# A change to a kernel

A Trainium2 kernel in raw Bass. Each change is traced through the code before it is run; then its result is given, and at the end why.

## The inputs

From the reference program:

~~~python
kernel_name = 'mk_xattn_seq_d2_seqx_r4_5fe2f9'
~~~

The reference program's inputs, by name, type and shape:

~~~text
x: float32 [32, 256, 256]
ctx_1024: float32 [32, 120, 256]
L0_xattn_Wq: float32 [256, 256]
L0_xattn_bq: float32 [256]
L0_xattn_Wk: float32 [256, 256]
L0_xattn_bk: float32 [256]
L0_xattn_Wv: float32 [256, 256]
L0_xattn_bv: float32 [256]
L0_xattn_Wo: float32 [256, 256]
L0_xattn_bo: float32 [256]
L0_xattn_W1: float32 [256, 1024]
L0_xattn_b1: float32 [1024]
L0_xattn_W2: float32 [1024, 256]
L0_xattn_b2: float32 [256]
L0_xattn_ln_q_g: float32 [256]
L0_xattn_ln_q_b: float32 [256]
L0_xattn_ln_ff_g: float32 [256]
L0_xattn_ln_ff_b: float32 [256]
L1_xattn_gamma: float32 [256]
L1_xattn_beta: float32 [256]
~~~

## The kernel

This version passes the check below. Parts that the changes do not touch are left out, as marked.

~~~python
from collections import namedtuple
from contextlib import ExitStack
import concourse.bass as bass
from concourse import mybir
F32 = mybir.dt.float32
F32R = mybir.dt.float32r
ALU = mybir.AluOpType
ACT = mybir.ActivationFunctionType
AX = mybir.AxisListType
Batch = namedtuple("Batch", "four slot")
def number(b):
    return 4 * b.four + b.slot
def odd(b):
    return b.slot % 2
def turn(b):
    return 2 * b.four + b.slot // 2 + 1
def done(b, per=1, k=None):
    return per * number(b) + (per if k is None else k)
def wait(eng, sem, count):
    if not isinstance(count, int) or count > 0:
        eng.wait_ge(sem, count)
def build(nc, x, ctx, Wq, bq, Wk, bk, Wv, bv, Wo, bo, W1, b1, W2, b2,
          ln_q_g, ln_q_b, ln_ff_g, ln_ff_b, gamma, beta, out):
    P = 128
    B, LQ, D = x.shape
    LK = ctx.shape[1]
    FF = W1.shape[1]
    H = 16
    DH = D // H
    QT = LQ // P
    KD = D // P
    PAIRS = H // 2
    NU = FF // (2 * P)
    BANK = 512
    VW = 32
    KVW = D + 2
    PARTS = 3
    LN_EPS = 1e-5
    Z_EPS = 1e-6
# ... lines 40 to 42 left out
    with es:
        def sb(name, shape, dt=F32):
            return es.enter_context(nc.sbuf_tensor(name, shape, dt))
        def sem(name):
            return es.enter_context(nc.semaphore(name))
# ... lines 48 to 52 left out
        cols = sb("cols", [P, 7, KD])
# ... lines 54 to 59 left out
        bo_all, b2_all = sb("bo_all", [P, D]), sb("b2_all", [P, D])
        gamma_all, beta_all = sb("gamma_all", [P, D]), sb("beta_all", [P, D])
# ... lines 62 to 75 left out
        k_hi, k_lo = sb("k_hi", [P, KD, LK], F32R), sb("k_lo", [P, KD, LK], F32R)
        q_stack = sb("q_stack", [P, 2, PAIRS, LQ], F32R)
        k_stack = sb("k_stack", [P, 2, PAIRS, LK], F32R)
        v_aug = sb("v_aug", [LK, 2, H, VW])
# ... lines 80 to 86 left out
        cnT_hi, cnT_lo = sb("cnT_hi", [P, KD, LQ], F32R), sb("cnT_lo", [P, KD, LQ], F32R)
        k_phi = sb("k_phi", [P, 4, KD, LK])
        c_hi, c_lo = sb("c_hi", [LK, 2, KVW], F32R), sb("c_lo", [LK, 2, KVW], F32R)
        kp_hi, kp_lo = sb("kp_hi", [P, KD, LK], F32R), sb("kp_lo", [P, KD, LK], F32R)
        mix_hi, mix_lo = sb("mix_hi", [LK, LQ], F32R), sb("mix_lo", [LK, LQ], F32R)
# ... lines 92 to 98 left out
        x2, q_phi = (late[:, 2 * BANK + i * QT * D:2 * BANK + (i + 1) * QT * D].rearrange("p (t e) -> p t e", t=QT)
                     for i in range(2))
        qpT_hi, qpT_lo = sb("qpT_hi", [P, KD, LQ], F32R), sb("qpT_lo", [P, KD, LQ], F32R)
        z_den, z_inv = sb("z_den", [P, QT]), sb("z_inv", [P, QT])
        x3_tiles = sb("x3_tiles", [P, 4, QT, D])
        x3, y, yg, y_out = (x3_tiles[:, i] for i in range(4))
# ... lines 105 to 110 left out
        w2_in = late[:].rearrange("p (c n) -> p c n", n=D)
        wqkvo_in = x3_tiles[:].rearrange("p i t e -> p (i t e)").rearrange("p (i k n) -> p i k n", i=4, k=KD)
        S = es.enter_context(nc.psum_tensor("S", [P, 4, BANK], F32))
        X = es.enter_context(nc.psum_tensor("X", [P, 4, BANK], F32))
        wq_loaded, wkv_loaded, small_loaded, w2_loaded, dense_small_loaded = (
            sem(n) for n in ("wq_loaded", "wkv_loaded", "small_loaded", "w2_loaded", "dense_small_loaded"))
        gain_loaded, wo_w1_loaded, b1_loaded, rows_loaded = sem("gain_loaded"), sem("wo_w1_loaded"), sem("b1_loaded"), sem("rows_loaded")
# ... lines 118 to 128 left out
        xT_ps, cT_ps, q_ps, k_ps, kv_rows_ps, mix_ps, s_ps, maxT_ps, st_ps, pv_ps, aug_ps = (
            sem(n) for n in ("xT_ps", "cT_ps", "q_ps", "k_ps", "kv_rows_ps", "mix_ps", "s_ps", "maxT_ps", "st_ps", "pv_ps",
                             "aug_ps"))
        cnT_ps, wo_ps, hT_ps, f1_ps, f2_ps, qpT_ps, la_ps = (
            sem(n) for n in ("cnT_ps", "wo_ps", "hT_ps", "f1_ps", "f2_ps", "qpT_ps", "la_ps"))
        xT_hid, cT_hid, q_hid, k_hid, k_copied, v_copied, c_exped, mix_hid, probs_set, aug_set = (
            sem(n) for n in ("xT_hid", "cT_hid", "q_hid", "k_hid", "k_copied", "v_copied", "c_exped", "mix_hid", "probs_set",
                             "aug_set"))
        maxT_hid, cnT_hid, hT_hid, th_set, a_hid, x2_exped, qpT_hid = (
            sem(n) for n in ("maxT_hid", "cnT_hid", "hT_hid", "th_set", "a_hid", "x2_exped", "qpT_hid"))
        stat1, mv1, xn_set, xT_split, cT_split, q_split, k_split, k_phi_set, kp_hid, kp_split, mix_split = (
            sem(n) for n in ("stat1", "mv1", "xn_set", "xT_split", "cT_split", "q_split", "k_split", "k_phi_set", "kp_hid",
# ... lines 141 to 149 stand in the diff
        mean1, mean2, mean3, shift1, shift2, shift3 = (
            sem(n) for n in ("mean1", "mean2", "mean3", "shift1", "shift2", "shift3"))
        y_set, yg_set, y_out_set = (sem(n) for n in ("y_set", "yg_set", "y_out_set"))
        SMALL_COUNT, DENSE_SMALL_COUNT, FIXED_COUNT = 16 * 3, 16 * 4, 3
# ... lines 154 to 166 left out
        def is_first(b):
            return isinstance(b.four, int) and b == Batch(0, 0)
        def is_last(b):
            return b is not None and isinstance(b.four, int) and number(b) == B - 1
        def k_bank(f):
            return 2 if is_first(f) else 1
        @block.sync
        def _(sp):
            def load_x(b):
                for sem_ in (x_bo_set, xn_set):
                    wait(sp, sem_, number(b) - 1)
                sp.dma_start(xs[:, odd(b)], x[bass.ds(number(b), 1)].rearrange("b (t p) d -> p (b t) d", p=P)
                             ).then_inc(x_loaded[odd(b)], 16)
            def load_c(b):
                for sem_ in (cT_ps, c_split):
                    wait(sp, sem_, number(b) - 3)
                sp.dma_start(cs[:, b.slot], ctx[bass.ds(number(b), 1)].rearrange("b k d -> k (b d)")
                             ).then_inc(c_loaded[b.slot], 16)
            def load_weight(dst, w, sem_):
                sp.dma_start(dst, w.rearrange("(k p) n -> p k n", p=P)).then_inc(sem_, 16)
            def load_columns(i, v, sem_):
                sp.dma_start(cols[:, i], v.rearrange("(k p) -> p k", p=P), allow_slow_non_contiguous=True).then_inc(sem_, 16)
# ... lines 189 to 193 left out
            load_weight(wqkvo_in[:, 1], Wk, wkv_loaded)
            load_weight(wqkvo_in[:, 2], Wv, wkv_loaded)
            sp.dma_start(bq_row, bq.rearrange("(a d) -> a d", a=1)).then_inc(small_loaded, 16)
            for g in range(KD):
                sp.dma_start(cols[:, 1, g:g + 1], bk[g * P:(g + 1) * P].rearrange("(j r o) -> r j o", r=2 * DH, o=1),
                             allow_slow_non_contiguous=True).then_inc(small_loaded, 16)
            load_x(Batch(0, 1))
            load_c(Batch(0, 1))
            load_weight(wqkvo_in[:, 3], Wo, wo_w1_loaded)
            load_weight(w1_in, W1, wo_w1_loaded)
            for i, v in ((2, bv), (5, ln_ff_g), (6, ln_ff_b)):
# ... lines 205 to 213 stand in the diff
                        sp.wait_ge(y_out_set, done(d) + t)
                        sp.dma_start(out[number(d), t * P:(t + 1) * P], y_out[:, t]).then_inc(stored, 16)
                    return
                sp.wait_ge(y_out_set, done(d))
                sp.dma_start(out[bass.ds(number(d), 1)].rearrange("b (t p) d -> p (b t) d", p=P), y_out
                             ).then_inc(stored, 16)
            def period(sp, g, f, a, b, d, e):
                def copy_queries():
                    if b is not None:
                        sp.wait_ge(st_ps, done(b, PAIRS))
                        settled(sp)
                    sp.wait_ge(q_split, done(f))
                    for part, src in enumerate((q_hi, q_hi, q_lo)):
                        sp.dma_start(q_stack[32 * part:32 * part + 32, odd(f)].bitcast(F32), src[:].bitcast(F32)
                                     ).then_inc(q_stacked, 16)
                def copy_keys():
                    if is_first(f):
                        sp.wait_ge(k_fixed, 9)
                    if a is not None:
                        sp.wait_ge(st_ps, done(a, PAIRS))
                        settled(sp)
                    sp.wait_ge(k_split, done(f))
                    settled(sp)
                    for part, src in enumerate((k_hi, k_lo, k_hi)):
                        for ab in range(2):
                            r = 32 * part + DH * ab
                            sp.dma_start(k_stack[r:r + DH, ab].bitcast(F32), src[64 * ab:64 * ab + 64].bitcast(F32)
# ... lines 241 to 244 left out
                if a is not None:
                    for ready, part, src in ((maxT_hid, 0, maxT_hi), (maxT_split, 1, maxT_lo)):
                        sp.wait_ge(ready, done(a))
                        sp.dma_start(q_stack[96 + 2 * part:98 + 2 * part, odd(a)].bitcast(F32),
                                     src[:].bitcast(F32)).then_inc(max_stacked, 16)
                if new:
                    load_x(g)
                if f is not None:
# ... lines 253 to 258 stand in the diff
            sp.wait_ge(stored, 16 * (B - 1 + QT))
        K_DMAS, Q_DMAS = PARTS * 2, PARTS
        @block.tensor
        def _(pe):
            def split_mm(out_, stat, mov, n):
                parts = [(c, s, m) for c in range(n) for s, m in ((0, 1), (1, 0), (0, 0))]
                for i, (c, s, m) in enumerate(parts):
                    last = nc.tensor.matmul(out_, stat(c, s), mov(c, m), start=(i == 0), stop=(i == len(parts) - 1))
                return last
            pe.wait_ge(ident_set, 2)
            def query_tilt():
                pe.wait_ge(wq_loaded, 16)
                pe.wait_ge(q_tilt_spread, 1)
                pe.wait_ge(small_loaded, SMALL_COUNT)
                for k in range(KD):
                    nc.tensor.matmul(S[:, 3, 0:D], q_tilt_wide[:, k], wqkvo_in[:, 0, k], start=(k == 0), stop=False)
                nc.tensor.matmul(S[:, 3, 0:D], q_tilt_row[:], bq_row, start=False, stop=True).then_inc(bq_ps, 1)
# ... lines 276 to 312 left out
            def q_phi_columns(e, a):
                pe.wait_ge(q_phi_set, done(e))
                if a is not None:
                    pe.wait_ge(q_split, done(a))
                rows_to_columns(X[:, 1], q_phi).then_inc(qpT_ps, 1)
            def last_q_phi_columns(e, t):
                pe.wait_ge(q_phi_set, done(e) + t)
# ... lines 320 to 322 left out
            def attention_rows(b):
                pe.wait_ge(aug_set, done(b, 2))
                pe.wait_ge(probs_set, done(b, PAIRS))
                for t in range(QT):
                    for G in range(H // 4):
                        last = nc.tensor.transpose(S[:, t, G * P:(G + 1) * P], aug[:, G, t * P:(t + 1) * P], ident[:])
                last.then_inc(aug_ps, 1)
            def project_kv(f, a, b):
                pe.wait_ge(cT_split, done(f))
                if b is not None:
                    pe.wait_ge(aug_set, done(b, 2))
                elif a is not None:
# ... lines 335 to 354 stand in the diff
                    pe.wait_ge(hT_split, done(d))
                    if b is not None:
                        pe.wait_ge(aug_set, done(b, 2))
                    else:
                        wait(pe, act_set, NU * number(d))
                if u == 1 and i == 0 and f is not None:
                    pe.wait_ge(v_copied, done(f))
                if u >= 2 and i == 0:
                    pe.wait_ge(act_set, done(d, NU, u - 1))
                m = 2 * u + i
                o = X[:, 2 + u % 2, i * LQ:(i + 1) * LQ]
# ... lines 366 to 371 left out
            def scores(a, b, e, t, half):
                if t == 0 and half == 0:
                    pe.wait_ge(k_stacked, 16 * K_DMAS * done(a))
                    pe.wait_ge(q_stacked, 16 * Q_DMAS * done(a))
# ... lines 376 to 382 stand in the diff
                    last = nc.tensor.matmul(S[:, p // 2, (p % 2) * LQ:(p % 2) * LQ + 2 * LK],
                                            q_stack[0:96, odd(a), p, t * P:(t + 1) * P],
                                            k_stack[0:96, :, p], start=True, stop=True)
                last.then_inc(s_ps, 1)
            def attention_columns(b, f, d, e):
# ... lines 388 to 391 left out
                elif e is not None:
                    pe.wait_ge(x2_set, done(e))
                rows_to_columns(X[:, 0], cn).then_inc(cnT_ps, 1)
# ... lines 395 to 401 stand in the diff
                    last = nc.tensor.transpose(X[:, k_bank(f), g * LK:(g + 1) * LK], k_rows[:, g * P:(g + 1) * P], ident[0:LK, 0:LK])
                last.then_inc(k_ps, 1)
            def project_o(b):
                pe.wait_ge(cnT_split, done(b))
                for t in range(QT):
                    last = split_mm(X[:, 0, t * D:(t + 1) * D], lambda c, s: (cnT_hi, cnT_lo)[s][:, c, t * P:(t + 1) * P],
                                    lambda c, m: (wo_hi, wo_lo)[m][:, c], KD)
                last.then_inc(wo_ps, 1)
            def max_columns(a):
                pe.wait_ge(max_set, done(a, 2 * QT))
                for t in range(QT):
                    last = nc.tensor.transpose(S[0:H, 0, t * P:(t + 1) * P],
                                               neg_max[:, t], ident[:])
                last.then_inc(maxT_ps, 1)
            def x_columns(f):
                pe.wait_ge(xn_set, done(f))
                if not is_first(f):
                    pe.wait_ge(k_split, done(f))
                rows_to_columns(X[:, 1], xn).then_inc(xT_ps, 1)
# ... lines 421 to 427 left out
            def hidden_columns(b, a):
                pe.wait_ge(hn_set, done(b))
# ... lines 430 to 460 left out
            def attend(a, d, f, G):
                pe.wait_ge(probs_set, done(a, PAIRS, 2 * G + 2))
                if G == 0:
                    pe.wait_ge(v_copied, done(a))
                    if d is not None:
                        pe.wait_ge(act_set, done(d, NU))
                    elif f is not None:
                        pe.wait_ge(v_copied, done(f))
# ... lines 469 to 474 left out
                if G % 2 == 1:
                    last.then_inc(pv_ps, 1)
            def period(pe, g, f, a, b, d, e):
# ... lines 478 to 485 left out
                if is_last(d):
                    up(0)
# ... lines 488 to 504 stand in the diff
                    if is_first(f):
                        query_tilt()
# ... lines 507 to 509 left out
                    q_phi_columns(e, a)
                if b is not None:
                    attention_rows(b)
# ... lines 513 to 526 stand in the diff
                        pe.wait_ge(w1_set, 1)
                    scores(a, b, e, 0, 0)
                up(1, [1])
# ... lines 530 to 533 left out
                if a is not None and is_first(a):
# ... lines 535 to 538 left out
                up(2)
                if f is not None and not is_first(f):
                    x_columns(f)
# ... lines 542 to 550 stand in the diff
                    project_q(f)
                    if is_first(f):
                        ffn_tilt()
# ... lines 554 to 571 left out
        def _(act):
            def columns_hi(dst, bank):
                return nc.scalar.copy(dst[:], X[:, bank].rearrange("p (k q) -> p k q", k=KD))
            def wo_high():
                act.wait_ge(wo_w1_loaded, 16 * 2)
                nc.scalar.copy(wo_hi[:], wqkvo_in[:, 3]).then_inc(dense_hid, 1)
# ... lines 578 to 580 left out
            def w1_high():
                act.wait_ge(w1_set, 1)
                for k in range(KD):
                    nc.scalar.copy(w1_hi[:, k], w1_in[:, k]).then_inc(dense_hid, 1)
            def period(act, g, f, a, b, d, e):
                def copy_attention(i):
                    act.wait_ge(pv_ps, done(b, 2, i + 1))
                    nc.scalar.copy(aug[:, 2 * i:2 * i + 2], X[:, 2 + i].rearrange("p (g q) -> p g q", g=2)
                                   ).then_inc(aug_set, 1)
                def hidden_hi(u):
                    if d is not None:
                        act.wait_ge(act_set, done(d, NU, u + 1))
                        if u == 0:
                            wait(act, f2_ps, number(d))
                        nc.scalar.copy(a_hi[:, u], act_f[:, u]).then_inc(a_hid, 1)
                def gate(u):
                    if d is not None:
                        act.wait_ge(f1_ps, done(d, NU, u + 1))
                        wait(act, act_set, NU * number(d) + u - 1)
                        nc.scalar.activation(th[:, u % 2], X[:, 2 + u % 2], ACT.Tanh, scale=0.5).then_inc(th_set, 1)
                def normalise(i, dst, src):
                    for t in range(QT):
                        last = nc.scalar.activation(dst[:, t], src[:, t], ACT.Identity, bias=shift[:, i, t:t + 1],
                                                    scale=rstd[:, i, t:t + 1])
                    return last
                if is_last(e):
                    for t in range(QT):
                        act.wait_ge(x2_mined, done(e) + t)
                        nc.scalar.activation(q_phi[:, t], q_phi[:, t], ACT.Exp).then_inc(x2_exped, 1)
                    for t in range(QT):
                        act.wait_ge(qpT_ps, done(e) + t)
# ... lines 612 to 618 stand in the diff
                    nc.scalar.activation(q_phi[:], q_phi[:], ACT.Exp).then_inc(x2_exped, 1)
                if b is not None:
                    wait(act, aug_ps, number(b))
                    copy_attention(0)
                    copy_attention(1)
                if f is not None:
                    act.wait_ge(cT_ps, done(f))
                    wait(act, kv_rows_ps, number(f))
                    nc.scalar.copy(cT_hi[:], X[:, 0, 0:KD * LK].rearrange("p (k q) -> p k q", k=KD)).then_inc(cT_hid, 1)
                if is_last(d):
                    gate(0)
                    gate(1)
                if e is not None:
                    act.wait_ge(qpT_ps, done(e))
                    wait(act, mix_ps, number(e))
                    columns_hi(qpT_hi, 1).then_inc(qpT_hid, 1)
                def x_high():
                    act.wait_ge(xT_ps, done(f))
                    wait(act, q_ps, number(f))
                    columns_hi(xT_hi, 1).then_inc(xT_hid, 1)
                def normalise_x():
                    act.wait_ge(shift1, done(f))
                    wait(act, xT_ps, number(f))
                    normalise(0, xn, xs[:, odd(f)]).then_inc(xn_set, 1)
                if f is not None:
                    if is_first(f):
                        normalise_x()
                        x_high()
                        act.wait_ge(wq_set, 1)
                        nc.scalar.copy(wq_hi[:], wq_raw[:]).then_inc(wq_hid, 1)
                    act.wait_ge(cT_split, done(f))
                    wait(act, kp_split, number(f) - 3)
                    nc.scalar.activation(k_phi[:, f.slot], X[:, 0, 0:KD * LK].rearrange("p (k q) -> p k q", k=KD),
                                         ACT.Relu, scale=-1.0).then_inc(c_mined, 1)
                    act.wait_ge(c_mined, done(f))
                    nc.scalar.activation(k_phi[:, f.slot], k_phi[:, f.slot], ACT.Exp, scale=-1.0).then_inc(c_exped, 1)
                    act.wait_ge(kv_rows_ps, done(f))
# ... lines 656 to 679 stand in the diff
                    if is_first(f):
                        act.wait_ge(small_loaded, SMALL_COUNT)
# ... lines 682 to 694 stand in the diff
                if a is not None:
                    act.wait_ge(maxT_ps, done(a))
                    wait(act, max_stacked, 16 * 2 * number(a))
                    nc.scalar.copy(maxT_hi[:], S[0:H, 0, 0:LQ]).then_inc(maxT_hid, 1)
                if b is not None:
# ... lines 700 to 706 stand in the diff
                    wait(act, f1_ps, NU * number(b))
                    nc.scalar.copy(hT_hi[:], S[:, 1].rearrange("p (k q) -> p k q", k=KD)).then_inc(hT_hid, 1)
                hidden_hi(3)
                if f is not None:
                    act.wait_ge(q_ps, done(f))
                    wait(act, q_stacked, 16 * Q_DMAS * number(f))
                    columns_hi(q_hi, 1).then_inc(q_hid, 1)
                    if is_first(f):
                        act.wait_ge(q_split, done(f))
                        for part, src in enumerate((q_hi, q_hi, q_lo)):
                            act.dma_start(q_stack[32 * part:32 * part + 32, odd(f)].bitcast(F32), src[:].bitcast(F32)
                                          ).then_inc(q_stacked, 16)
                        wo_high()
                if a is not None:
                    if is_first(a):
                        act.wait_ge(dense_set, 1)
                    wait(act, pv_ps, 2 * number(a))
                    for p in range(PAIRS):
                        act.wait_ge(st_ps, done(a, PAIRS, p + 1))
                        nc.scalar.activation(probs[:, 2 * p:2 * p + 2], S[0:LK, p % 4].rearrange("k (h q) -> k h q", h=2),
                                             ACT.Exp).then_inc(probs_set, 1)
# ... lines 728 to 731 left out
            nc.scalar.copy(wkv_hi[:, :, D:2 * D], wqkvo_in[:, 2]).then_inc(w_hid, 1)
# ... lines 733 to 735 left out
        def _(dve):
# ... lines 737 to 763 left out
            def spread_dense():
                dve.wait_ge(dense_small_loaded, DENSE_SMALL_COUNT)
                V.tensor_tensor(tilt[:, 1], cols[:, 6], cols[:, 5], ALU.subtract).then_inc(ff_tilt_set, 1)
                for k in range(KD):
                    V.tensor_scalar(bv_wide[:, k], ones[:, 0:P], cols[:, 2, k:k + 1], None, ALU.mult)
                dve.wait_ge(ff_tilt_set, 1)
                for k in range(KD):
                    last = V.tensor_scalar(ff_tilt_wide[:, k], ones[:, 0:P], tilt[:, 1, k:k + 1], 1.0 / D, ALU.mult, ALU.mult)
                last.then_inc(dense_spread, 1)
# ... lines 773 to 775 left out
            def w2_low():
                dve.wait_ge(dense_hid, 2)
                V.scalar_tensor_tensor(out=w2_lo[:], in0=w2_in, scalar=0.5, in1=w2_hi[:].bitcast(F32), op0=ALU.mult,
                                       op1=ALU.subtract)
# ... lines 780 to 790 left out
            def dense_rows():
                dve.wait_ge(rows_ps, 1)
                V.tensor_copy(bo_all[:], X[:, 2, 0:D]).then_inc(dense_set, 1)
# ... lines 794 to 803 left out
            def lo_part(dst, src, hi):
                return V.tensor_tensor(dst, src, hi.bitcast(F32), ALU.subtract)
# ... lines 806 to 809 left out
            def maxima(a, t, half):
# ... lines 811 to 813 left out
                pairs = slice(half * PAIRS // 2, (half + 1) * PAIRS // 2)
                V.tensor_reduce(neg_max[:, t].rearrange("p (a m) -> p m a", a=2)[:, pairs],
                                S[:].rearrange("p b n -> p (b n)").rearrange("p (m n) -> p m n", n=LQ)[:, pairs, 0:2 * LK]
                                .rearrange("p m (a k) -> p m a k", a=2),
                                axis=AX.X, op=ALU.max, negate=True).then_inc(max_set, 1)
            def hidden(d, u):
                dve.wait_ge(th_set, done(d, NU, u + 1))
# ... lines 821 to 837 stand in the diff
                V.reciprocal(den_inv[:], heads[:, :, :, DH]).then_inc(den_set, 1)
                dve.wait_ge(den_set, done(d))
                wait(dve, cnT_ps, number(d))
                for t in range(QT):
                    for g in range(KD):
                        val = heads[:, t, :, 0:DH].rearrange("p (j g a) e -> p g j a e", g=KD, a=2)[:, g]
                        inv = den_inv[:, t].rearrange("p (j g a) -> p g j a", g=KD, a=2)[:, g]
                        last = V.tensor_tensor(cn[:, t, g * P:(g + 1) * P].rearrange("p (j a e) -> p j a e", a=2, e=DH),
                                               val, inv[:, :, :, None].to_broadcast([P, H // 4, 2, DH]), ALU.mult)
                last.then_inc(cn_set, 1)
# ... lines 848 to 853 stand in the diff
                V.tensor_scalar(q_phi[:], x2[:], 0.0, None, ALU.min).then_inc(x2_mined, 1)
                dve.wait_ge(x2_exped, done(e))
                V.scalar_tensor_tensor(out=flat(q_phi), in0=flat(q_phi), scalar=-1.0, in1=flat(x2), op0=ALU.add,
                                       op1=ALU.max).then_inc(q_phi_set, 1)
# ... lines 858 to 863 stand in the diff
                    wait(dve, qpT_ps, number(e))
                    V.tensor_scalar(q_phi[:, t], x2[:, t], 0.0, None, ALU.min).then_inc(x2_mined, 1)
                for t in range(QT):
                    dve.wait_ge(x2_exped, done(e) + t)
                    V.scalar_tensor_tensor(out=q_phi[:, t], in0=q_phi[:, t], scalar=-1.0, in1=x2[:, t], op0=ALU.add,
                                           op1=ALU.max).then_inc(q_phi_set, 1)
                for t in range(QT):
                    dve.wait_ge(qpT_hid, done(e) + t)
                    columns = slice(t * P, (t + 1) * P)
# ... lines 873 to 887 stand in the diff
                dve.wait_ge(stat3, done(e) + t)
                V.bn_aggr(mv[:, 2, t], stats[:, 2, t]).then_inc(mv3, 1)
                dve.wait_ge(mv3, done(e) + t)
                V.scalar_tensor_tensor(out=yg[:, t], in0=x3[:, t], scalar=mv[:, 2, t, 0:1], in1=gamma_all[:],
                                       op0=ALU.subtract, op1=ALU.mult).then_inc(yg_set, 1)
            def last_scaled(e, t):
# ... lines 894 to 896 left out
                V.scalar_tensor_tensor(out=y_out[:, t], in0=yg[:, t], scalar=rstd[:, 2, t:t + 1], in1=beta_all[:],
                                       op0=ALU.mult, op1=ALU.add).then_inc(y_out_set, 1)
            def period(dve, g, f, a, b, d, e):
                if is_last(e):
                    last_elu(e)
                    for t in range(QT):
                        last_out(e, t)
# ... lines 904 to 909 stand in the diff
                if e is not None:
                    elu_x2(e)
                if f is not None:
                    dve.wait_ge(cT_hid, done(f))
                    lo_part(cT_lo[:], X[:, 0, 0:KD * LK].rearrange("p (k q) -> p k q", k=KD), cT_hi[:]).then_inc(cT_split, 1)
                    if is_first(f):
# ... lines 916 to 918 left out
                    if a is not None and is_first(a):
                        w1_tilted()
                if is_last(d):
                    hidden(d, 0)
                    hidden(d, 1)
                if e is not None:
                    dve.wait_ge(qpT_hid, done(e))
                    lo_part(qpT_lo[:], bank(1), qpT_hi[:]).then_inc(qpT_split, 1)
                if b is not None:
                    attention_out(b)
                if f is not None:
                    dve.wait_ge(c_exped, done(f))
                    V.scalar_tensor_tensor(out=k_phi[:, f.slot].rearrange("p k q -> p (k q)"),
                                           in0=k_phi[:, f.slot].rearrange("p k q -> p (k q)"), scalar=-1.0,
                                           in1=X[:, 0, 0:KD * LK], op0=ALU.add, op1=ALU.max).then_inc(k_phi_set, 1)
                if e is not None:
# ... lines 935 to 965 stand in the diff
                    wait(dve, x1_b2_set, number(b))
                    wait(dve, hn_set, number(b))
                    V.tensor_tensor(x1[:], bank(0), x_bo[:], ALU.add).then_inc(x1_set, 1)
                    dve.wait_ge(x1_set, done(b))
                    row_stats(1, x1, stat2)
                if b is not None:
                    mean_variance(1, stat2, mv2, b)
# ... lines 973 to 976 left out
                if f is not None and not is_first(f):
# ... lines 978 to 980 left out
                if a is not None:
                    dve.wait_ge(maxT_hid, done(a))
                    wait(dve, max_stacked, 16 * 2 * number(a))
                    lo_part(maxT_lo[:], S[0:H, 0, 0:LQ], maxT_hi[:]).then_inc(maxT_split, 1)
# ... lines 985 to 989 left out
                if b is not None:
                    dve.wait_ge(hT_hid, done(b))
                    lo_part(hT_lo[:], S[:, 1].rearrange("p (k q) -> p k q", k=KD), hT_hi[:]).then_inc(hT_split, 1)
                if e is not None:
                    dve.wait_ge(x3_set, done(e))
                    wait(dve, mean3, number(e))
                    row_stats(2, x3, stat3)
                if f is not None:
                    dve.wait_ge(q_hid, done(f))
                    lo_part(q_lo[:], bank(1), q_hi[:]).then_inc(q_split, 1)
                    if is_first(f):
                        wo_low()
                if d is not None:
                    dve.wait_ge(k_phi_set, done(d))
                    wait(dve, mix_ps, number(d))
# ... lines 1005 to 1010 stand in the diff
                    row_stats(0, xs[:, odd(g)], stat1)
                if d is not None:
                    dve.wait_ge(kp_hid, done(d))
# ... lines 1014 to 1021 stand in the diff
            dve.wait_ge(gain_loaded, 16 * 2)
            V.tensor_tensor(tilt[:, 0], cols[:, 4], cols[:, 3], ALU.subtract).then_inc(q_tilt_set, 1)
            V.tensor_scalar(q_gain[:], cols[:, 3], SCALE, None, ALU.mult).then_inc(gain_set, 1)
            dve.wait_ge(ones_set, 1)
            dve.wait_ge(q_tilt_set, 1)
            for k in range(KD):
                last = V.tensor_scalar(q_tilt_wide[:, k], ones[:, 0:P], tilt[:, 0, k:k + 1], SCALE / D, ALU.mult, ALU.mult)
            last.then_inc(q_tilt_spread, 1)
            dve.wait_ge(wq_loaded, 16)
            for dst, src in zip(chunks(wq_raw, permuted), chunks(wqkvo_in[:, 0], raw)):
                last = V.tensor_copy(dst, src)
# ... lines 1033 to 1035 left out
        def _(pool):
            G = nc.gpsimd
            G.memset(ident[:], 0.0).then_inc(ident_set, 1)
# ... lines 1039 to 1042 left out
            G.memset(v_aug[:], 0.0).then_inc(fixed_set, 1)
            pool.wait_ge(fixed_set, 1)
            G.memset(v_aug[:, :, :, DH:DH + 1], 1.0).then_inc(fixed_set, 1)
            G.memset(c_hi[:, :, D:D + 1].bitcast(F32), 1.0)
            G.memset(c_hi[:, :, D + 1:KVW].bitcast(F32), 0.0)
            G.memset(c_lo[:, :, D:KVW].bitcast(F32), 0.0).then_inc(fixed_set, 1)
# ... lines 1049 to 1077 left out
            def period(pool, g, f, a, b, d, e):
                if is_last(e):
                    for t in range(QT):
                        pool.wait_ge(mv3, done(e) + t)
# ... lines 1082 to 1087 left out
                def hidden_lo(u):
                    if d is not None:
# ... lines 1090 to 1092 left out
                        G.tensor_tensor(a_lo[:, u], act_f[:, u], a_hi[:, u].bitcast(F32), ALU.subtract).then_inc(a_split, 1)
                if d is not None:
                    pool.wait_ge(c_loaded[d.slot], 16 * (d.four + 1))
                    wait(pool, la_ps, QT * (number(d) - 1))
                    settled(pool)
                    G.tensor_scalar(c_hi[:, odd(d), 0:D], cs[:, d.slot], 1.0, 0.0, ALU.mult, ALU.add).then_inc(c_hid, 1)
# ... lines 1099 to 1104 stand in the diff
                hidden_lo(1)
                if a is not None:
                    if is_first(a):
                        pool.wait_ge(dense_set, 1)
                    pool.wait_ge(x_loaded[odd(a)], 16 * turn(a))
                    wait(pool, x1_set, number(a))
                    for t in range(QT):
                        last = G.tensor_tensor(x_bo[:, t], xs[:, odd(a), t], bo_all[:], ALU.add)
# ... lines 1113 to 1115 left out
                if b is not None:
                    if is_first(b):
                        pool.wait_ge(rows_loaded, 16 * 3)
                    pool.wait_ge(x1_set, done(b))
                    wait(pool, x2_set, number(b) - 1)
# ... lines 1121 to 1127 left out
            def fill_key_rows():
                pool.wait_ge(fixed_set, FIXED_COUNT)
                G.memset(k_stack[:].bitcast(F32), 0.0).then_inc(k_fixed, 1)
# ... lines 1131 to 1154 left out
~~~

## The check

Each version is built for the chip and then run in the instruction-level simulator with its race detector on. The run must end, and the outputs must be finite and agree with the reference within bounds. A version can fail by a data race, a semaphore race, a deadlock, NaN or inf, wrong values, a read of memory that it has not written, or a refusal by the build. The simulator fills memory that was never written with NaN and refuses most reads of bytes that still belong to an earlier tile.

## Change 1, to the kernel above

~~~diff
--- before.py
+++ after.py
@@ -141,9 +141,9 @@
                              "kp_split", "mix_split"))
         max_set, maxT_split, den_set, cn_set, cnT_split = (
             sem(n) for n in ("max_set", "maxT_split", "den_set", "cn_set", "cnT_split"))
-        x1_set, stat2, mv2, hn_set, hT_split, act_set, x2_set, q_phi_set, qpT_split, z_set, z_inved, x3_set, stat3, mv3 = (
+        x1_set, stat2, mv2, hn_set, hT_split, act_set, x2_set, q_phi_set, qpT_split, z_set, z_inved, mixed, x3_set, stat3, mv3 = (
             sem(n) for n in ("x1_set", "stat2", "mv2", "hn_set", "hT_split", "act_set", "x2_set", "q_phi_set", "qpT_split",
-                             "z_set", "z_inved", "x3_set", "stat3", "mv3"))
+                             "z_set", "z_inved", "mixed", "x3_set", "stat3", "mv3"))
         c_mined, c_hid, c_split, x_bo_set, var1, rstd1, var2, rstd2, x1_b2_set, a_split, x2_mined, var3, rstd3 = (
             sem(n) for n in ("c_mined", "c_hid", "c_split", "x_bo_set", "var1", "rstd1", "var2", "rstd2", "x1_b2_set",
                              "a_split", "x2_mined", "var3", "rstd3"))
@@ -205,9 +205,6 @@
                 load_columns(i, v, dense_small_loaded)
             sp.dma_start(b1_row, b1.rearrange("(a d) -> a d", a=1)).then_inc(b1_loaded, 16)
             sp.dma_start(bo_row, bo.rearrange("(a d) -> a d", a=1)).then_inc(dense_small_loaded, 16)
-            load_weight(w2_in, W2, w2_loaded)
-            for dst, v in ((b2_all, b2), (gamma_all, gamma), (beta_all, beta)):
-                sp.dma_start(dst[:], v.rearrange("(a d) -> a d", a=1).to_broadcast([P, D])).then_inc(rows_loaded, 16)
             def store(d):
                 if is_last(d):
                     for t in range(QT):
@@ -253,6 +250,10 @@
                     if not is_first(f):
                         copy_queries()
                     copy_keys()
+                    if is_first(f):
+                        load_weight(w2_in, W2, w2_loaded)
+                        for dst, v in ((b2_all, b2), (gamma_all, gamma), (beta_all, beta)):
+                            sp.dma_start(dst[:], v.rearrange("(a d) -> a d", a=1).to_broadcast([P, D])).then_inc(rows_loaded, 16)
                 if e is not None:
                     store(e)
             periods(sp, period)
@@ -335,20 +336,20 @@
                     pe.wait_ge(v_copied, done(a))
                 split_mm(X[0:LK, 3, 0:2 * D], lambda c, s: (cT_hi, cT_lo)[s][:, c],
                          lambda c, m: (wkv_hi, wkv_lo)[m][:, c], KD).then_inc(kv_rows_ps, 1)
-            def mixing(e):
+            def mixing(e, b):
                 pe.wait_ge(qpT_split, done(e) + (QT - 1 if is_last(e) else 0))
                 pe.wait_ge(kp_split, done(e))
-                split_mm(X[0:LK, 1, 0:LQ], lambda c, s: (kp_hi, kp_lo)[s][:, c],
+                if b is not None:
+                    pe.wait_ge(probs_set, done(b, PAIRS))
+                else:
+                    wait(pe, mixed, number(e))
+                split_mm(S[0:LK, 2, 0:LQ], lambda c, s: (kp_hi, kp_lo)[s][:, c],
                          lambda c, m: (qpT_hi, qpT_lo)[m][:, c], KD).then_inc(mix_ps, 1)
-            def linear_attention(e, b):
+            def linear_attention(e):
                 pe.wait_ge(mix_split, done(e))
                 pe.wait_ge(c_split, done(e))
-                if b is not None:
-                    pe.wait_ge(probs_set, done(b, PAIRS))
-                else:
-                    pe.wait_ge(x3_set, number(e))
-                for t in range(QT):
-                    split_mm(S[:, 2 + t, 0:KVW], lambda _, s: (mix_hi, mix_lo)[s][:, t * P:(t + 1) * P],
+                for t in range(QT):
+                    split_mm(S[:, 3 - t, 0:KVW], lambda _, s: (mix_hi, mix_lo)[s][:, t * P:(t + 1) * P],
                              lambda _, m: (c_hi, c_lo)[m][:, odd(e)], 1).then_inc(la_ps, 1)
             def ffn_up(d, b, f, u, i):
                 if u == 0 and i == 0:
@@ -376,7 +377,7 @@
                     if b is not None:
                         pe.wait_ge(cn_set, done(b))
                 if t == 0 and half == 1 and e is not None:
-                    pe.wait_ge(x3_set, done(e))
+                    pe.wait_ge(mixed, done(e))
                 if t > 0:
                     pe.wait_ge(max_set, done(a, 2 * QT, 2 * (t - 1) + half + 1))
                 for p in range(half * PAIRS // 2, (half + 1) * PAIRS // 2):
@@ -395,7 +396,7 @@
             def k_columns(f, a, e):
                 pe.wait_ge(k_copied, done(f))
                 if e is not None:
-                    pe.wait_ge(mix_split, done(e))
+                    pe.wait_ge(qpT_split, done(e))
                 elif a is not None:
                     pe.wait_ge(q_split, done(a))
                 for g in range(KD):
@@ -488,17 +489,17 @@
                     up(1)
                     q_phi_columns(e, a)
                     up(2)
-                    mixing(e)
+                    mixing(e, b)
                     up(3)
-                    linear_attention(e, b)
+                    linear_attention(e)
                     for u in range(NU):
                         down(u)
                     return
                 if is_last(e):
                     for t in range(QT):
                         last_q_phi_columns(e, t)
-                    mixing(e)
-                    linear_attention(e, b)
+                    mixing(e, b)
+                    linear_attention(e)
                     return
                 if f is not None:
                     context_columns(f, a, d, e)
@@ -513,14 +514,14 @@
                 if f is not None:
                     project_kv(f, a, b)
                 if e is not None:
-                    mixing(e)
+                    mixing(e, b)
+                if f is not None:
+                    k_columns(f, a, e)
                 up(0)
                 if e is not None:
-                    linear_attention(e, b)
+                    linear_attention(e)
                 if b is not None:
                     attention_columns(b, f, d, e)
-                if f is not None:
-                    k_columns(f, a, e)
                 up(1, [0])
                 if a is not None:
                     if is_first(a):
@@ -542,9 +543,9 @@
                 if a is not None and is_first(a):
                     spread_bo(f, 1)
                 up(3)
+                if a is not None:
+                    max_columns(a)
                 down(0)
-                if a is not None:
-                    max_columns(a)
                 if f is not None:
                     if is_first(f):
                         pe.wait_ge(wq_split, 1)
@@ -612,7 +613,7 @@
                         nc.scalar.copy(qpT_hi[:, :, t * P:(t + 1) * P],
                                        X[:, 1 + t, 0:KD * P].rearrange("p (k q) -> p k q", k=KD)).then_inc(qpT_hid, 1)
                     act.wait_ge(mix_ps, done(e))
-                    nc.scalar.copy(mix_hi[:], X[0:LK, 1, 0:LQ]).then_inc(mix_hid, 1)
+                    nc.scalar.copy(mix_hi[:], S[0:LK, 2, 0:LQ]).then_inc(mix_hid, 1)
                     return
                 if e is not None:
                     act.wait_ge(x2_mined, done(e))
@@ -656,24 +657,13 @@
                     wait(act, k_ps, number(f))
                     nc.scalar.copy(k_rows[:], X[0:LK, 3, 0:D]).then_inc(k_copied, 1)
                 if e is not None:
+                    if is_last(d):
+                        gate(2)
                     act.wait_ge(mix_ps, done(e))
                     wait(act, la_ps, QT * number(e))
-                    nc.scalar.copy(mix_hi[:], X[0:LK, 1, 0:LQ]).then_inc(mix_hid, 1)
-                if f is not None:
-                    wait(act, pv_ps, 2 * (number(f) - 1))
-                    for g_ in range(KD):
-                        last = nc.scalar.copy(
-                            v_aug[:, odd(f)].rearrange("k (j g a) w -> k g j a w", g=KD, a=2)[:, g_, :, :, 0:DH],
-                            X[0:LK, 3, D + g_ * P:D + (g_ + 1) * P].rearrange("k (j a e) -> k j a e", a=2, e=DH))
-                    last.then_inc(v_copied, 1)
-                    if not is_first(f):
-                        normalise_x()
-                if b is not None:
-                    act.wait_ge(cnT_ps, done(b))
-                    wait(act, wo_ps, number(b))
-                    columns_hi(cnT_hi, 0).then_inc(cnT_hid, 1)
-                if not is_last(d):
-                    gate(0)
+                    nc.scalar.copy(mix_hi[:], S[0:LK, 2, 0:LQ]).then_inc(mix_hid, 1)
+                    if is_last(d):
+                        gate(3)
                 if f is not None:
                     act.wait_ge(k_ps, done(f))
                     wait(act, k_stacked, 16 * K_DMAS * number(f))
@@ -682,13 +672,34 @@
                     for g_ in range(KD):
                         nc.scalar.activation(k_hi[:, g_], X[:, k_bank(f), g_ * LK:(g_ + 1) * LK], ACT.Identity,
                                              bias=cols[:, 1, g_:g_ + 1]).then_inc(k_hid, 1)
+                    wait(act, pv_ps, 2 * (number(f) - 1))
+                    for g_ in range(KD):
+                        last = nc.scalar.copy(
+                            v_aug[:, odd(f)].rearrange("k (j g a) w -> k g j a w", g=KD, a=2)[:, g_, :, :, 0:DH],
+                            X[0:LK, 3, D + g_ * P:D + (g_ + 1) * P].rearrange("k (j a e) -> k j a e", a=2, e=DH))
+                    last.then_inc(v_copied, 1)
+                if not is_last(d):
+                    gate(0)
+                if b is not None:
+                    act.wait_ge(cnT_ps, done(b))
+                    wait(act, wo_ps, number(b))
+                    columns_hi(cnT_hi, 0).then_inc(cnT_hid, 1)
+                if e is not None:
+                    act.wait_ge(z_inved, done(e))
+                    wait(act, y_set, number(e))
+                    for t in range(QT):
+                        last = nc.scalar.activation(x3[:, t], S[:, 3 - t, 0:D], ACT.Identity, scale=z_inv[:, t:t + 1])
+                    last.then_inc(mixed, 1)
                 if a is not None and is_first(a):
                     w2_high()
                     w1_high()
                 if not is_last(d):
                     gate(1)
                 hidden_hi(0)
-                gate(2)
+                if f is not None and not is_first(f):
+                    normalise_x()
+                if not is_last(d):
+                    gate(2)
                 if f is not None and not is_first(f):
                     x_high()
                 hidden_hi(1)
@@ -700,7 +711,8 @@
                     act.wait_ge(shift2, done(b))
                     wait(act, hT_ps, number(b))
                     normalise(1, hn, x1).then_inc(hn_set, 1)
-                gate(3)
+                if not is_last(d):
+                    gate(3)
                 hidden_hi(2)
                 if b is not None:
                     act.wait_ge(hT_ps, done(b))
@@ -821,17 +833,13 @@
                 wait(dve, a_split, NU * number(d))
                 V.scalar_tensor_tensor(out=act_f[:, u], in0=th[:, u % 2], scalar=1.0, in1=X[:, 2 + u % 2],
                                        op0=ALU.add, op1=ALU.mult).then_inc(act_set, 1)
-            def residual_out(e):
+            def mixed_scale(e):
                 dve.wait_ge(la_ps, done(e, QT))
-                V.tensor_scalar(z_den[:], S[:, 2:4, D], Z_EPS, None, ALU.add).then_inc(z_set, 1)
+                for t in range(QT):
+                    last = V.tensor_scalar(z_den[:, t:t + 1], S[:, 3 - t, D:D + 1], Z_EPS, None, ALU.add)
+                last.then_inc(z_set, 1)
                 dve.wait_ge(z_set, done(e))
                 V.reciprocal(z_inv[:], z_den[:]).then_inc(z_inved, 1)
-                dve.wait_ge(z_inved, done(e))
-                wait(dve, y_set, number(e))
-                for t in range(QT):
-                    last = V.scalar_tensor_tensor(out=x3[:, t], in0=S[:, 2 + t, 0:D], scalar=z_inv[:, t:t + 1],
-                                                  in1=x2[:, t], op0=ALU.mult, op1=ALU.add)
-                last.then_inc(x3_set, 1)
             def attention_out(d):
                 dve.wait_ge(aug_ps, done(d))
                 heads = S[:, 0:QT].rearrange("p t (h w) -> p t h w", w=VW)
@@ -848,6 +856,7 @@
             def elu_x2(e):
                 dve.wait_ge(f2_ps, done(e))
                 dve.wait_ge(x1_b2_set, done(e))
+                wait(dve, x3_set, number(e))
                 V.tensor_tensor(x2[:], bank(0), x1_b2[:, odd(e)], ALU.add).then_inc(x2_set, 1)
                 dve.wait_ge(x2_set, done(e))
                 wait(dve, qpT_ps, number(e))
@@ -858,6 +867,7 @@
             def last_elu(e):
                 dve.wait_ge(f2_ps, done(e))
                 dve.wait_ge(x1_b2_set, done(e))
+                wait(dve, x3_set, number(e))
                 for t in range(QT):
                     V.tensor_tensor(x2[:, t], X[:, 0, t * D:(t + 1) * D], x1_b2[:, odd(e), t], ALU.add).then_inc(x2_set, 1)
                     dve.wait_ge(x2_set, done(e) + t)
@@ -873,15 +883,15 @@
                     lo_part(qpT_lo[:, :, columns], X[:, 1 + t, 0:KD * P].rearrange("p (k q) -> p k q", k=KD),
                             qpT_hi[:, :, columns]).then_inc(qpT_split, 1)
                 dve.wait_ge(mix_hid, done(e))
-                lo_part(mix_lo[:], X[0:LK, 1, 0:LQ], mix_hi[:]).then_inc(mix_split, 1)
+                lo_part(mix_lo[:], S[0:LK, 2, 0:LQ], mix_hi[:]).then_inc(mix_split, 1)
             def last_out(e, t):
                 dve.wait_ge(la_ps, done(e, QT, t + 1))
-                V.tensor_scalar(z_den[:, t:t + 1], S[:, 2 + t, D:D + 1], Z_EPS, None, ALU.add).then_inc(z_set, 1)
+                V.tensor_scalar(z_den[:, t:t + 1], S[:, 3 - t, D:D + 1], Z_EPS, None, ALU.add).then_inc(z_set, 1)
                 dve.wait_ge(z_set, done(e) + t)
                 V.reciprocal(z_inv[:, t:t + 1], z_den[:, t:t + 1]).then_inc(z_inved, 1)
                 dve.wait_ge(z_inved, done(e) + t)
                 wait(dve, y_out_set, number(e))
-                V.scalar_tensor_tensor(out=x3[:, t], in0=S[:, 2 + t, 0:D], scalar=z_inv[:, t:t + 1],
+                V.scalar_tensor_tensor(out=x3[:, t], in0=S[:, 3 - t, 0:D], scalar=z_inv[:, t:t + 1],
                                        in1=x2[:, t], op0=ALU.mult, op1=ALU.add).then_inc(x3_set, 1)
                 dve.wait_ge(x3_set, done(e) + t)
                 V.bn_stats(stats[:, 2, t], x3[:, t]).then_inc(stat3, 1)
@@ -904,6 +914,17 @@
                     for t in range(QT):
                         last_scaled(e, t)
                     return
+                def key_low():
+                    dve.wait_ge(k_hid, done(f, KD))
+                    if is_first(f):
+                        dve.wait_ge(small_loaded, SMALL_COUNT)
+                    for c in range(KD):
+                        last = V.scalar_tensor_tensor(out=k_lo[:, c], in0=X[:, k_bank(f), c * LK:(c + 1) * LK],
+                                                      scalar=cols[:, 1, c:c + 1], in1=k_hi[:, c].bitcast(F32), op0=ALU.add,
+                                                      op1=ALU.subtract)
+                    last.then_inc(k_split, 1)
+                    if is_first(f):
+                        spread_dense()
                 def x_low():
                     dve.wait_ge(xT_hid, done(f))
                     lo_part(xT_lo[:], bank(1), xT_hi[:]).then_inc(xT_split, 1)
@@ -935,31 +956,24 @@
                     if is_last(d):
                         hidden(d, 2)
                     dve.wait_ge(mix_hid, done(e))
-                    lo_part(mix_lo[:], X[0:LK, 1, 0:LQ], mix_hi[:]).then_inc(mix_split, 1)
+                    lo_part(mix_lo[:], S[0:LK, 2, 0:LQ], mix_hi[:]).then_inc(mix_split, 1)
                     if is_last(d):
                         hidden(d, 3)
-                    residual_out(e)
+                    elif f is not None:
+                        key_low()
+                    mixed_scale(e)
+                elif f is not None:
+                    key_low()
+                if d is not None and not is_last(d):
+                    hidden(d, 0)
                 if b is not None:
                     dve.wait_ge(cnT_hid, done(b))
                     lo_part(cnT_lo[:], bank(0), cnT_hi[:]).then_inc(cnT_split, 1)
-                if d is not None and not is_last(d):
-                    hidden(d, 0)
                 if a is not None:
                     maxima(a, 0, 0)
                     maxima(a, 0, 1)
                 if d is not None and not is_last(d):
                     hidden(d, 1)
-                if f is not None:
-                    dve.wait_ge(k_hid, done(f, KD))
-                    if is_first(f):
-                        dve.wait_ge(small_loaded, SMALL_COUNT)
-                    for c in range(KD):
-                        last = V.scalar_tensor_tensor(out=k_lo[:, c], in0=X[:, k_bank(f), c * LK:(c + 1) * LK],
-                                                      scalar=cols[:, 1, c:c + 1], in1=k_hi[:, c].bitcast(F32), op0=ALU.add,
-                                                      op1=ALU.subtract)
-                    last.then_inc(k_split, 1)
-                    if is_first(f):
-                        spread_dense()
                 if b is not None:
                     dve.wait_ge(wo_ps, done(b))
                     dve.wait_ge(x_bo_set, done(b))
@@ -1005,6 +1019,8 @@
                     V.tensor_copy(kp_hi[:], k_phi[:, d.slot]).then_inc(kp_hid, 1)
                 if e is not None:
                     mean_variance(2, stat3, mv3, e)
+                if a is not None and is_first(a):
+                    w2_low()
                 if g is not None and not is_first(g):
                     dve.wait_ge(x_loaded[odd(g)], 16 * turn(g))
                     wait(dve, mean1, number(g))
@@ -1014,8 +1030,6 @@
                     lo_part(kp_lo[:], k_phi[:, d.slot], kp_hi[:]).then_inc(kp_split, 1)
                 if g is not None and not is_first(g):
                     mean_variance(0, stat1, mv1, g)
-                if a is not None and is_first(a):
-                    w2_low()
             dve.wait_ge(x_loaded[0], 16)
             row_stats(0, xs[:, 0], stat1)
             mean_variance(0, stat1, mv1, Batch(0, 0))
@@ -1099,6 +1113,12 @@
                     pool.wait_ge(c_hid, done(d))
                     G.tensor_tensor(c_lo[:, odd(d), 0:D], cs[:, d.slot], c_hi[:, odd(d), 0:D].bitcast(F32),
                                     ALU.subtract).then_inc(c_split, 1)
+                if e is not None:
+                    pool.wait_ge(mixed, done(e))
+                    pool.wait_ge(x2_set, done(e))
+                    for t in range(QT):
+                        last = G.tensor_tensor(x3[:, t], x3[:, t], x2[:, t], ALU.add)
+                    last.then_inc(x3_set, 1)
                 hidden_lo(0)
                 if b is not None:
                     scale_and_shift(1, mv2, var2, rstd2, mean2, shift2, hn_set, b, 1.0)
~~~

### Trace

**Step 1, the diff in its order.**
- Semaphores: `mixed` is added.
- sync: the W2 load (`late`) and three row loads move from the preamble to the end of the first `f` period, after `copy_keys()`.
- tensor: `mixing(e, b)` writes S bank 2 instead of X bank 1 and takes over the S wait. `linear_attention` writes banks 3 then 2. Scores wait `mixed`. `k_columns` waits `qpT_split` and comes before `up(0)`. `max_columns` comes before `down(0)`.
- scalar: mix_hi reads S bank 2. The k_hi and v_aug copies change order. gate(0) precedes cnT_hi. A new x3 scale reads S banks 3 and 2. `normalise_x` moves later. gates 2 and 3 of the last d move earlier.
- vector: `mixed_scale` replaces `residual_out`. There are `x3_set` waits before x2 writes, `key_low` is early, hidden 0 precedes cnT_lo, and `w2_low` is slightly earlier.
- gpsimd: a new `x3 += x2` increments `x3_set`.

**Step 2, stage distances.** `k_stack` is rewritten after `st_ps` of a, `q_stack[odd(f)]` after b, and hT made for b is used by the FFN as d. The waits fit f=n, a=n-1, b=n-2, d=n-3, e=n-4. With e=0: f=4, a=3, b=2, d=1.

**Step 3, can mixing overwrite live S bank 2?** For e=0, PE waits `probs_set` at done(2,8)=24, so the Exp reads of batch 2 are over, and its maxima reads came before those. The former linear-attention result in bank 2 is read by `mixed_scale` and the new ACT copy. At a middle trip, e=5 and b=7: `scores(7, …, 0, 1)` of the previous period waited `mixed` done(4)=5, and the `probs_set` count of 64 comes after it. In the drain b is None and `wait(pe, mixed, number(e))` applies: with e=B-2 it needs B-2, the count after e-1; with e=B-1 it needs B-1. Both counts are reached by non-last periods, and the last period never increments `mixed`. The bank is free each time.

**Step 4, linear attention over its own input.** t=0 writes bank 3 and t=1 writes bank 2, where mix was. PE first runs `pe.wait_ge(mix_split, done(e))`. DVE increments that after `mix_hid`, so both readers have finished. `attention_rows(b)` and `heads` use banks 0 and 1. Bank 3 was freed by the wait in Step 3. The Trainium skill's PSUM page makes two engines on one bank and quadrant an error, even for two reads. DVE reads the denominators only after la_ps done(e,2), and ACT starts after `z_inved`, which follows `z_set`. The next PE write there is scores half 1, held by `pe.wait_ge(mixed, done(e))`. Half 0 touches only banks 0 and 1. No overlap results.

**Step 5, X bank 1.** q_phi columns occupy it, ACT copies them, and DVE subtracts and sets `qpT_split`. `k_columns` now waits exactly that. Mix no longer lives there, so the dropped `mix_split` wait protects nothing. `x_columns` waits `k_split(f)`. With e None, `q_split(a)` holds; the first f uses bank 2, with no d present. The last e writes banks 1 and 2 in lines partly left out, not altered here.

**Step 6, X banks 2 and 3 after the ACT reorder.** v_aug now follows k_hi. `up(1,[0])` writes bank 3 after `v_copied(f)`. Does any place rely on k_split implying v_copied? `project_kv` waits v_copied(a) or aug_set, and attend waits v_copied(f) itself, so bank 3 does not depend on the old order. gate(0) reads bank 2 after f1_ps.

**Step 7, a cycle in the steady period?** PE: mixing, k_columns, up(0), LA, attention_columns, up(1,[0]), scores. ACT: k_rows, mix_hi, k_hi, v_aug, gate(0), cnT_hi, x3 scale, gate(1). DVE: k_phi, mix_lo, key_low, mixed_scale, hidden 0, cnT_lo, maxima.
- k_columns needs k_copied, which ACT gives before mix_hi.
- LA needs mix_split, which precedes key_low on DVE; key_low needs only k_hid.
- mixed_scale needs LA, which needs neither gate(0) nor cnT.
- cnT_hi needs attention_columns, whose cn came earlier on DVE.
- Scores half 1 need `mixed`, and ACT reaches it from z_inved and cnT_ps without needing scores.
- gate(1) needs up(1,[1]), which follows only scores half 0.
- x_columns follows up(2); normalise_x precedes gate(2) and needs hidden_hi(0), so act_set for u=0. x_high comes after gate(2).

The chain has a start at every link.

**Step 8, last d.** ACT: gates 0 and 1, qpT_hi, gate 2, mix_hi, gate 3. PE: up(1), q_phi, up(2), mixing, up(3), LA. DVE: hidden 0 and 1, qpT_lo, hidden 2, mix_lo, hidden 3, mixed_scale. up(3) needs two hidden steps; gate 3 needs act_set 4·d+2. This order advances. The guards `if not is_last(d)` prevent a second gate 2 or 3, and f is None there, so the `elif` loses no key_low.

**Step 9, max_columns before down(0).** It waits all four maxima. Those printed do not need down(0), since hidden_hi(0) waits only the former batch's `f2_ps`. The later maxima's placement is left out, but DVE's maxT_lo already required them earlier in its own stream.

**Step 10, x3, x2 and z_inv across engines.** ACT writes x3 after `y_set` number(e). Pool adds after `mixed` and `x2_set`. DVE statistics wait `x3_set`. Next x2: `wait(dve, x3_set, number(e))` precedes the overwrite in both ELU paths, so Pool's read is closed. In the last period Pool returns before the add and DVE increments x3_set; by then DVE has seen all B-1 Pool increments, so no increment is confused. z_inv for e+1 is written after la_ps, and its mixing lies behind the previous `mixed`. Where y is computed is left out. If that were on Pool after the add of the next batch it would block, but DVE formerly waited the same count with Pool feeding stats; no printed line shows such a cycle.
Operands: Pool touches SBUF only. ACT reads PSUM with a [P,1] scale into SBUF. `S[:, 3 - t, D:D + 1]` is column 256, inside KVW=258.

**Step 11, Pool's new blocking wait.** x3 add waits for ACT's `mixed`, whose inputs need no Pool work of this period: shift1(f) and x_bo(b) come from earlier periods. hidden_lo, shift2(b) and x_bo(a) only follow later.

**Step 12, delayed W2.** `late` is 2·512+2·512=2048 columns with x2 and q_phi in its second half. SP issues the load after k_split(0). `w2_high` runs in period 1 (its wait on `w2_loaded` is left out), and w2_low follows `dense_hid` 2. x2 is first written in period 4 by the same DVE. Rows are awaited by Pool with 16·3 at the first b. SP's first-period waits need nothing from period 1. x3's first ACT write, over Wq bytes, follows PE's early reads through la_ps and z_inved.

**Step 13, forecast.** No fault was found. The riskiest new access is ACT's scaled read of S banks 3 and 2, closed before by `act.wait_ge(z_inved, done(e))` and after by `pe.wait_ge(mixed, done(e))`. Remaining doubt lies in left-out lines around y and the FFN. A pass is expected.

Verdict before the run: it passes the check (chance of passing: 86 in 100).

### Result

The version passed the check. It also gave the right result on a Trainium2 chip.

## Why change 1 passed

A near version deadlocked:

~~~text
DeadlockException: Deadlock detected!
simulate(): machine quiescent with 5 timeline(s) still parked — deadlock:
  Core 0: ACT waits for DVE, DVE waits for ACT.
  Core 0: ACT is stuck at I-12641 (EventSemaphore, just before kernel.py:687): z_inved (Sem202) is 30 and must be >= 31. DVE I-15804 (Reciprocal, kernel.py:836) would add 1, but comes 7 instructions after I-15793, where DVE is stuck; 2 more instructions would add to it.
[cut]
~~~

From that version to this one:

~~~diff
--- before.py
+++ after.py
@@ -658,7 +658,11 @@
                     nc.scalar.copy(k_rows[:], X[0:LK, 3, 0:D]).then_inc(k_copied, 1)
                 if e is not None:
+                    if is_last(d):
+                        gate(2)
                     act.wait_ge(mix_ps, done(e))
                     wait(act, la_ps, QT * number(e))
                     nc.scalar.copy(mix_hi[:], S[0:LK, 2, 0:LQ]).then_inc(mix_hid, 1)
+                    if is_last(d):
+                        gate(3)
                 if f is not None:
                     act.wait_ge(k_ps, done(f))
@@ -695,5 +699,6 @@
                 if f is not None and not is_first(f):
                     normalise_x()
-                gate(2)
+                if not is_last(d):
+                    gate(2)
                 if f is not None and not is_first(f):
                     x_high()
@@ -707,5 +712,6 @@
                     wait(act, hT_ps, number(b))
                     normalise(1, hn, x1).then_inc(hn_set, 1)
-                gate(3)
+                if not is_last(d):
+                    gate(3)
                 hidden_hi(2)
                 if b is not None:
~~~

The easiest break was the period of the last `d`, with `e` one batch behind. The vector queue runs `hidden(d, 2)`, the `mix_lo` step, `hidden(d, 3)`, then `mixed_scale(e)`, which sets `z_inved`. The scalar queue's new x3 scale waits for `z_inved`. `hidden(d, 2)` and `hidden(d, 3)` need `th_set` from `gate(2)` and `gate(3)`, so both gates must stand ahead of that wait. The passing version puts them around the `mix_hi` copy under `if is_last(d):`.

The near version left both gates after the scale. Its message has ACT at `z_inved` 30 of 31, so `done(e)` is 31 and `number(e)` is 30. DVE is stuck at I-15793, ahead of the Reciprocal I-15804. The message does not name DVE's semaphore; it is likely `th_set` in `hidden(d, 2)`. The "2 more instructions" fit the two reciprocals of `last_out` for the last batch.

In other periods `mixed_scale` precedes `hidden(d, 0)`, so later gates do no harm there. The rule is from the code and message: each queue's blocking waits form the cycle. For the S banks, `act.wait_ge(z_inved, done(e))` and `pe.wait_ge(mixed, done(e))` keep the engines apart.

The trace in hindsight. The forecast was right. Step 8 decided it: it walks the last `d` with gates 2 and 3 ahead of `mixed_scale`, though it does not say that the scale's wait would otherwise close a cycle.
False steps:
- Step 9, "`hidden_hi(0)` waits only the former batch's `f2_ps`": it also waits `act_set` at `done(d, NU, 1)`.
- Step 10, "DVE formerly waited the same count with Pool feeding stats": formerly DVE itself wrote x3 and incremented `x3_set` in `residual_out`; Pool did not produce x3.
- Step 6, "attend waits v_copied(f) itself": it does so only when `d` is None. With `d` present it waits `act_set` at `done(d, NU)`, which covers `v_copied(f)` indirectly, because `ffn_up` waits `v_copied(f)` at `u == 1` and `i == 0`.

Steps 5, 9, 10 and 12 lean on left-out lines: the last transposes, later maxima, y, and the declaration of `late` and the `w2_loaded` wait. The pass settles these doubts for the tested run; the chip run gave the right result.

To carry over. When a change puts a new cross-engine wait into an in-order queue of a pipelined kernel, walk the drain periods apart from the steady ones. There, check that everything the other queue needs before its increment is issued ahead of the new wait.
